# Offline planner: choice of engine for the early row sums, and the modelled length of the narrow own-pair pieces

A Trainium2 kernel in raw Bass, reviewed for correctness before it was run.

## The reference

~~~python
import numpy as np
import jax
import jax.numpy as jnp
def _softmax(x, axis=-1):
    return jax.nn.softmax(x, axis=axis)
def _gelu(x):
    return jax.nn.gelu(x, approximate=True)
def _silu(x):
    return jax.nn.silu(x)
def _sigmoid(x):
    return jax.nn.sigmoid(x)
def _layernorm(x, axis=-1, eps=1e-05):
    m = jnp.mean(x, axis=axis, keepdims=True)
    v = jnp.var(x, axis=axis, keepdims=True)
    return (x - m) / jnp.sqrt(v + eps)
def _scatter_add(tgt, idx, src, axis=0):
    return tgt.at[idx].add(src)
def _segment_sum(src, seg, n):
    return jax.ops.segment_sum(src, seg, n)
kernel_name = 'mk_dlrm_tower_d1_rec_r8_09a21f'
def setup_inputs(seed: int=0):
    np.random.seed(seed)
    _w = jnp.asarray
    def _rec_inputs():
        import jax
        import jax.numpy as jnp
        _tk = jax.random.key(seed)
        dense_ctx = jax.random.normal(jax.random.fold_in(_tk, 190), (1024, 16), jnp.float32)
        ids = jnp.stack([jax.random.randint(jax.random.fold_in(_tk, 200 + f), (1024,), 0, v, jnp.int32) for f, v in enumerate([1000, 1000, 12500, 1250, 125000, 125000, 1000, 1250, 125000, 1000, 12500, 12500, 1000, 1250, 1250, 1250, 12500, 12500, 1250, 1000, 1250, 12500, 12500, 1000, 1250, 1250, 12500, 1000, 1000, 1000, 1000, 1000])], axis=1)
        tbl_0 = 0.05 * jax.random.normal(jax.random.fold_in(_tk, 500 + 0), (1000, 64), jnp.float32)
        tbl_1 = 0.05 * jax.random.normal(jax.random.fold_in(_tk, 500 + 1), (1000, 64), jnp.float32)
        tbl_2 = 0.05 * jax.random.normal(jax.random.fold_in(_tk, 500 + 2), (12500, 64), jnp.float32)
        tbl_3 = 0.05 * jax.random.normal(jax.random.fold_in(_tk, 500 + 3), (1250, 64), jnp.float32)
        tbl_4 = 0.05 * jax.random.normal(jax.random.fold_in(_tk, 500 + 4), (125000, 64), jnp.float32)
        tbl_5 = 0.05 * jax.random.normal(jax.random.fold_in(_tk, 500 + 5), (125000, 64), jnp.float32)
        tbl_6 = 0.05 * jax.random.normal(jax.random.fold_in(_tk, 500 + 6), (1000, 64), jnp.float32)
        tbl_7 = 0.05 * jax.random.normal(jax.random.fold_in(_tk, 500 + 7), (1250, 64), jnp.float32)
        tbl_8 = 0.05 * jax.random.normal(jax.random.fold_in(_tk, 500 + 8), (125000, 64), jnp.float32)
        tbl_9 = 0.05 * jax.random.normal(jax.random.fold_in(_tk, 500 + 9), (1000, 64), jnp.float32)
        tbl_10 = 0.05 * jax.random.normal(jax.random.fold_in(_tk, 500 + 10), (12500, 64), jnp.float32)
        tbl_11 = 0.05 * jax.random.normal(jax.random.fold_in(_tk, 500 + 11), (12500, 64), jnp.float32)
        tbl_12 = 0.05 * jax.random.normal(jax.random.fold_in(_tk, 500 + 12), (1000, 64), jnp.float32)
        tbl_13 = 0.05 * jax.random.normal(jax.random.fold_in(_tk, 500 + 13), (1250, 64), jnp.float32)
        tbl_14 = 0.05 * jax.random.normal(jax.random.fold_in(_tk, 500 + 14), (1250, 64), jnp.float32)
        tbl_15 = 0.05 * jax.random.normal(jax.random.fold_in(_tk, 500 + 15), (1250, 64), jnp.float32)
        tbl_16 = 0.05 * jax.random.normal(jax.random.fold_in(_tk, 500 + 16), (12500, 64), jnp.float32)
        tbl_17 = 0.05 * jax.random.normal(jax.random.fold_in(_tk, 500 + 17), (12500, 64), jnp.float32)
        tbl_18 = 0.05 * jax.random.normal(jax.random.fold_in(_tk, 500 + 18), (1250, 64), jnp.float32)
        tbl_19 = 0.05 * jax.random.normal(jax.random.fold_in(_tk, 500 + 19), (1000, 64), jnp.float32)
        tbl_20 = 0.05 * jax.random.normal(jax.random.fold_in(_tk, 500 + 20), (1250, 64), jnp.float32)
        tbl_21 = 0.05 * jax.random.normal(jax.random.fold_in(_tk, 500 + 21), (12500, 64), jnp.float32)
        tbl_22 = 0.05 * jax.random.normal(jax.random.fold_in(_tk, 500 + 22), (12500, 64), jnp.float32)
        tbl_23 = 0.05 * jax.random.normal(jax.random.fold_in(_tk, 500 + 23), (1000, 64), jnp.float32)
        tbl_24 = 0.05 * jax.random.normal(jax.random.fold_in(_tk, 500 + 24), (1250, 64), jnp.float32)
        tbl_25 = 0.05 * jax.random.normal(jax.random.fold_in(_tk, 500 + 25), (1250, 64), jnp.float32)
        tbl_26 = 0.05 * jax.random.normal(jax.random.fold_in(_tk, 500 + 26), (12500, 64), jnp.float32)
        tbl_27 = 0.05 * jax.random.normal(jax.random.fold_in(_tk, 500 + 27), (1000, 64), jnp.float32)
        tbl_28 = 0.05 * jax.random.normal(jax.random.fold_in(_tk, 500 + 28), (1000, 64), jnp.float32)
        tbl_29 = 0.05 * jax.random.normal(jax.random.fold_in(_tk, 500 + 29), (1000, 64), jnp.float32)
        tbl_30 = 0.05 * jax.random.normal(jax.random.fold_in(_tk, 500 + 30), (1000, 64), jnp.float32)
        tbl_31 = 0.05 * jax.random.normal(jax.random.fold_in(_tk, 500 + 31), (1000, 64), jnp.float32)
        _rk = jax.random.fold_in(_tk, 7)
        W_top1 = 0.0441942 * jax.random.normal(jax.random.fold_in(_tk, 801), (512, 512), jnp.float32)
        W_top2 = 0.0441942 * jax.random.normal(jax.random.fold_in(_tk, 802), (512, 256), jnp.float32)
        W_top3 = 0.0625 * jax.random.normal(jax.random.fold_in(_tk, 803), (256, 1), jnp.float32)
        b_top1 = jnp.zeros((512,), jnp.float32)
        b_top2 = jnp.zeros((256,), jnp.float32)
        return (dense_ctx, ids, tbl_0, tbl_1, tbl_2, tbl_3, tbl_4, tbl_5, tbl_6, tbl_7, tbl_8, tbl_9, tbl_10, tbl_11, tbl_12, tbl_13, tbl_14, tbl_15, tbl_16, tbl_17, tbl_18, tbl_19, tbl_20, tbl_21, tbl_22, tbl_23, tbl_24, tbl_25, tbl_26, tbl_27, tbl_28, tbl_29, tbl_30, tbl_31, W_top1, b_top1, W_top2, b_top2, W_top3)
    dense_ctx, ids, tbl_0, tbl_1, tbl_2, tbl_3, tbl_4, tbl_5, tbl_6, tbl_7, tbl_8, tbl_9, tbl_10, tbl_11, tbl_12, tbl_13, tbl_14, tbl_15, tbl_16, tbl_17, tbl_18, tbl_19, tbl_20, tbl_21, tbl_22, tbl_23, tbl_24, tbl_25, tbl_26, tbl_27, tbl_28, tbl_29, tbl_30, tbl_31, W_top1, b_top1, W_top2, b_top2, W_top3 = _rec_inputs()
    def _L0_rec_setup():
        import jax, jax.numpy as jnp
        import numpy as np
        key = jax.random.key(seed)
        k1, k2 = jax.random.split(key)
        B, F, D = (512, 32, 64)
        P = F * (F - 1) // 2
        x = jax.random.normal(k1, (B, F, D), dtype=jnp.float32)
        W = jax.random.normal(k2, (P, D, D), dtype=jnp.float32) * (1.0 / np.sqrt(D))
        return {'x': x, 'W': W}
    _L0_rec_all = _L0_rec_setup()
    _L0_rec_in = {k: v for k, v in _L0_rec_all.items() if k in ('W',)}
    del _L0_rec_all
    return {'dense_ctx': dense_ctx, 'ids': ids, 'tbl_0': tbl_0, 'tbl_1': tbl_1, 'tbl_2': tbl_2, 'tbl_3': tbl_3, 'tbl_4': tbl_4, 'tbl_5': tbl_5, 'tbl_6': tbl_6, 'tbl_7': tbl_7, 'tbl_8': tbl_8, 'tbl_9': tbl_9, 'tbl_10': tbl_10, 'tbl_11': tbl_11, 'tbl_12': tbl_12, 'tbl_13': tbl_13, 'tbl_14': tbl_14, 'tbl_15': tbl_15, 'tbl_16': tbl_16, 'tbl_17': tbl_17, 'tbl_18': tbl_18, 'tbl_19': tbl_19, 'tbl_20': tbl_20, 'tbl_21': tbl_21, 'tbl_22': tbl_22, 'tbl_23': tbl_23, 'tbl_24': tbl_24, 'tbl_25': tbl_25, 'tbl_26': tbl_26, 'tbl_27': tbl_27, 'tbl_28': tbl_28, 'tbl_29': tbl_29, 'tbl_30': tbl_30, 'tbl_31': tbl_31, 'W_top1': W_top1, 'b_top1': b_top1, 'W_top2': W_top2, 'b_top2': b_top2, 'W_top3': W_top3, 'L0_rec_W': _L0_rec_in['W']}
def reference(dense_ctx, ids, tbl_0, tbl_1, tbl_2, tbl_3, tbl_4, tbl_5, tbl_6, tbl_7, tbl_8, tbl_9, tbl_10, tbl_11, tbl_12, tbl_13, tbl_14, tbl_15, tbl_16, tbl_17, tbl_18, tbl_19, tbl_20, tbl_21, tbl_22, tbl_23, tbl_24, tbl_25, tbl_26, tbl_27, tbl_28, tbl_29, tbl_30, tbl_31, W_top1, b_top1, W_top2, b_top2, W_top3, L0_rec_W):
    import jax
    import jax.numpy as jnp
    def _L0_rec_ref(x, W):
        import jax, jax.numpy as jnp
        import numpy as np
        F = x.shape[1]
        idx_i, idx_j = np.triu_indices(F, k=1)
        xi = x[:, idx_i, :]
        xj = x[:, idx_j, :]
        left = jnp.einsum('bpd,pde->bpe', xi, W)
        out = jnp.sum(left * xj, axis=-1)
        return out
    e = jnp.stack([tbl_0[ids[:, 0]], tbl_1[ids[:, 1]], tbl_2[ids[:, 2]], tbl_3[ids[:, 3]], tbl_4[ids[:, 4]], tbl_5[ids[:, 5]], tbl_6[ids[:, 6]], tbl_7[ids[:, 7]], tbl_8[ids[:, 8]], tbl_9[ids[:, 9]], tbl_10[ids[:, 10]], tbl_11[ids[:, 11]], tbl_12[ids[:, 12]], tbl_13[ids[:, 13]], tbl_14[ids[:, 14]], tbl_15[ids[:, 15]], tbl_16[ids[:, 16]], tbl_17[ids[:, 17]], tbl_18[ids[:, 18]], tbl_19[ids[:, 19]], tbl_20[ids[:, 20]], tbl_21[ids[:, 21]], tbl_22[ids[:, 22]], tbl_23[ids[:, 23]], tbl_24[ids[:, 24]], tbl_25[ids[:, 25]], tbl_26[ids[:, 26]], tbl_27[ids[:, 27]], tbl_28[ids[:, 28]], tbl_29[ids[:, 29]], tbl_30[ids[:, 30]], tbl_31[ids[:, 31]]], axis=1)
    z = _L0_rec_ref(e, L0_rec_W)
    z = z.reshape(z.shape[0], -1)
    h = jnp.concatenate([z, dense_ctx], axis=1)
    h = jnp.maximum(h @ W_top1 + b_top1, 0.0)
    h = jnp.maximum(h @ W_top2 + b_top2, 0.0)
    y = h @ W_top3
    return y
_drawn_inputs = setup_inputs
def setup_inputs(seed=0):
    import zlib
    import numpy as np
    out = dict(_drawn_inputs(seed))
    spreads = {'b_top1': (0.0, 0.1), 'b_top2': (0.0, 0.1)}
    factors = {}
    for name, (base, spread) in spreads.items():
        noise = np.random.default_rng([zlib.crc32(name.encode()), seed]).standard_normal(out[name].shape)
        drawn = base * np.exp(spread * noise) if base else spread * noise
        out[name] = jnp.asarray(drawn.astype(out[name].dtype))
    for name, factor in factors.items():
        out[name] = (out[name] * factor).astype(out[name].dtype)
    return out
~~~

## The kernel before

This version passed the check below.

Parts that the change does not touch are left out, as marked.

~~~python
from contextlib import ExitStack
import numpy as np
import concourse.bass as bass
from concourse import mybir
ALU = mybir.AluOpType
ACT = mybir.ActivationFunctionType
AX = mybir.AxisListType
F32 = mybir.dt.float32
P = 128
B = 1024
F = 32
D = 64
FP = F // 2
BANK = 512
QB = 256
QUARTERS = B // QB
QT = QB // P
TILES = B // P
NPAIR = F * (F - 1) // 2
NCTX = 16
UNITS = [(0, 1), (1, 1), (2, 2), (4, 2), (6, 2)]
LAST = QUARTERS - 1
CHUNKS = 4
SUMS = 64
H1, H2 = 512, 256
MLP_SUMS = H1 // P + H2 // P + 1
RING = 3
LAG = 2
TURN = 4
COLUMN_PRODS = 6
ROW_PRODS = 5
BATCHES = {0: [1, 1, 1, 1, 1, 1, 1, 1, 2, 2, 2, 2], 1: [2, 2, 2, 2, 2, 2, 4]}
MLP_STAGES = [("zT", 0), ("layer1", 0), ("layer1", 1), ("layer1", 2), ("layer1", 3), ("layer2", 0), ("layer2", 1), ("layer3", 0)]
MLP_APART = 6
X_WAIT, MLP_WAIT, LATER = 14, 20, 2
WORK, NARROW, OWN, SUM, SET, TRANSPOSE, LAYER, SWITCH, RELOAD = 0.87, 1.2, 1.85, 0.215, 0.15, 0.12, 1.72, 0.1, 0.12
MULTIPLY, ROWSUM_DVE, ROWSUM_ACT, ROWSUM_POOL, COPY, RELU, SIGNAL = 1.23, 1.23, 3.9, 4.8, 0.6, 0.47, 0.12
GATHER, LANDING, W_FIRST, W_PAIR = 2.5, 9.5, 6.0, 0.1
ACT_SLACK, DVE_SLACK, MARGIN, NEAR, LAST_LEAD, POOL_AFTER = 1.5, 0.6, 1.0, 0.3, 0.04, 4.0
def first_pair(i):
    return sum(F - 1 - a for a in range(i))
def pair(i, j):
    return first_pair(i) + j - i - 1
def w_base(m):
    return sum(F - 2 * a for a in range(m))
W_COLUMNS = w_base(FP)
def row_chunks(m):
    return [] if m > 10 else {3: [12, 8], 2: [12, 7], 1: [12, 8], 0: [12, 7]}.get(m, [12])
def column_groups(m):
    return [k for k in range(m + 1, FP) if not any(c <= k < c + 4 for c in row_chunks(m))]
ROW_UNITS = [(m, c) for m in range(FP - 1, -1, -1) for c in row_chunks(m)]
def make_parts():
    parts, single = [], None
    for m in range(FP - 1, -1, -1):
        ks = column_groups(m)
        if m % 8 == 0:
            parts.append(m)
        if len(ks) % 2:
            if single is None:
                single = (m, ks[-1])
            else:
                parts.append((single, (m, ks[-1])))
                single = None
            ks = ks[:-1]
        parts += [((m, k), (m, k + 1)) for k in reversed(ks[::2])]
    return parts
PARTS = make_parts()
OWN_PARTS = [a for a, x in enumerate(PARTS) if isinstance(x, int)]
def make_work():
    columns, rows = [], []
    for u, (first, tiles) in enumerate(UNITS):
        if tiles == QT:
            columns += [("own" if a in OWN_PARTS else "columns", u, (a,)) for a in range(len(PARTS))]
        else:
            plain = [a for a in range(len(PARTS)) if a not in OWN_PARTS]
            columns += [("columns", u, (a, b)) for a, b in zip(plain[::2], plain[1::2])] + [("own", u, tuple(OWN_PARTS))]
        for m in range(FP - 1, -1, -1):
            rows += [("rows", u, first + t, m, c) for c in row_chunks(m) for t in range(tiles)]
    return columns, rows
def until(pieces):
    return [sum(x[1] <= u for x in pieces) for u in range(len(UNITS))]
def width(u):
    return P * UNITS[u][1]
def quarter(u):
    return UNITS[u][0] // QT
def last_unit(q):
    return max(u for u in range(len(UNITS)) if quarter(u) == q)
def before(u):
    return last_unit(quarter(u) - 2) if quarter(u) >= 2 else None
def least_field(x):
    if x[0] == "rows":
        return x[3]
    return min(m for a in x[2] for m in (fields_of(PARTS[a])))
def fields_of(part):
    return range(part, part + 8) if isinstance(part, int) else [m for m, k in part]
def z_row(v):
    return 32 * (v % 4) + 2 * (v % SUMS // 4)
def w1_rows():
    index = np.zeros((P, CHUNKS), np.int32)
    for a, part in enumerate(PARTS):
        if a in OWN_PARTS:
            for g in range(4):
                for r in (0, 1):
                    m = part + 2 * g + 1 - r
                    index[z_row(2 * a + g // 2) + r, g % 2] = pair(2 * m, 2 * m + 1)
            continue
        for half, (m, k) in enumerate(part):
            for odd in (0, 1):
                for j in (0, 1):
                    index[z_row(2 * a + odd) + j, half] = pair(2 * m + odd, 2 * k + j)
    of = np.zeros(2 * P, np.int32)
    for n, (m, c) in enumerate(ROW_UNITS):
        for odd in (0, 1):
            for j in range(8):
                of[16 * n + 8 * odd + j] = pair(2 * m + odd, 2 * c + j)
    of[2 * P - NCTX:] = NPAIR + np.arange(NCTX)
    index[:, 2:] = of.reshape(2, P).T
    return index
def make_batches():
    batches = []
    for u in range(len(UNITS)):
        m = FP
        for n in BATCHES.get(u, [2] * (FP // 2)):
            batches.append((u, list(range(m - 1, m - 1 - n, -1))))
            m -= n
    return batches
def make_sums(work):
    return [(w, p, o, 2 * a + o) for w, x in enumerate(work) if x[0] != "rows" for p, a in enumerate(x[2]) for o in (0, 1)]
class Order:
    def __init__(self):
        self.columns, self.rows = make_work()
        self.columns_until, self.rows_until = until(self.columns), until(self.rows)
        self.batches = make_batches()
        self.plan, self.work = [], []
        self.pe = self.dve = self.act = self.pool = self.bank = 0.0
        self.fill, self.held, self.x_work = None, False, 0
        self.end = []
        self.left = [0.0] * RING
        self.column_work, self.row_work, self.waiting = [], [], []
        self.row_end, self.sum_end, self.z_end = {}, {}, {}
        self.turns = self.batch = 0
        self.x_ready = {}
        self.mlp, self.stage, self.mlp_ready, self.mlp_work = 0, 0, 0.0, -99
        self.w_ready, t = {}, W_FIRST
        for m in range(FP - 1, -1, -1):
            t += (2 * (F - 1 - 2 * m) - 1) * W_PAIR
            self.w_ready[m] = t
    def unit_of(self, n):
        return self.columns[min(n, len(self.columns) - 1)][1]
    def done(self, u):
        return len(self.column_work) >= self.columns_until[u] and len(self.row_work) >= self.rows_until[u]
    def landed(self, u, m):
        first, tiles = UNITS[u]
        begin, v = GATHER * FP * first, before(u)
        if v is not None:
            if not self.done(v):
                return None
            begin = max(begin, max(e for e, x in zip(self.end, self.work) if x[1] <= v))
        return begin + GATHER * tiles * (FP - m) + LANDING
    def on_pe(self, what, begin, length):
        late = begin > self.pe + 0.01
        self.pe = max(begin, self.pe) + (SWITCH if what != self.fill else RELOAD if late else 0) + length
        self.fill = what
    def on_act(self, length):
        self.act = max(self.act, self.pe + SIGNAL) + length
        return self.act
    def by_act(self, n):
        self.act = max(self.act, self.end[self.row_work[n]] + SIGNAL) + ROWSUM_ACT
        self.row_end[n] = self.act
        self.plan += [("rowsum0", self.row_work[n]), ("rowsum1", self.row_work[n])]
    def by_dve(self, n):
        self.dve = max(self.dve, self.end[self.row_work[n]] + SIGNAL) + ROWSUM_DVE
        self.row_end[n] = self.dve
        self.plan.append(("rowsum", self.row_work[n]))
    def by_pool(self, n):
        self.pool = max(self.pool, self.end[self.row_work[n]] + SIGNAL) + ROWSUM_POOL
        self.row_end[n] = self.pool
        self.plan.append(("poolsum", self.row_work[n]))
    def sum_rows(self, now, limit):
        gathered = self.landed(len(UNITS) - 1, 0)
        while self.waiting:
            ready = self.end[self.row_work[self.waiting[0]]] + SIGNAL
            if max(self.act, ready) <= now + ACT_SLACK:
                self.by_act(self.waiting.pop(0))
            elif gathered is not None and max(self.pool, gathered - POOL_AFTER, ready) <= now + ACT_SLACK:
                self.by_pool(self.waiting.pop(0))
            elif max(self.dve, ready) + ROWSUM_DVE <= limit + DVE_SLACK:
                self.by_dve(self.waiting.pop(0))
            else:
                return
    def force_rows(self):
        n = self.waiting.pop(0)
        ready = self.end[self.row_work[n]] + SIGNAL
        (self.by_dve if max(self.dve, ready) + ROWSUM_DVE <= max(self.act, ready) + ROWSUM_ACT else self.by_act)(n)
    def x_candidate(self):
        if self.batch < len(self.batches) and not self.held:
            q, fields = self.batches[self.batch]
            rows = self.landed(q, fields[-1])
            if rows is not None:
                return max(rows, self.bank) + SIGNAL
        return None
    def sum_candidate(self):
        n = TURN * self.turns
        if n + TURN > len(self.column_work) or self.end[self.column_work[n + TURN - 1]] + SIGNAL > self.pe + NEAR:
            return None
        u = self.unit_of(n)
        return max(self.pe, self.z_end[u - 1] + SIGNAL) if u and n == self.columns_until[u - 1] else self.pe
    def mlp_candidate(self):
        q = self.mlp
        if q > LAST or q == LAST and self.stage:
            return None
        what, n = MLP_STAGES[self.stage]
        if what == "zT":
            rows = self.rows_until[last_unit(q)]
            if len(self.row_work) < rows or any(r < rows for r in self.waiting):
                return None
            ready = max(self.row_end[r] for r in range(rows))
        elif (what, n) == ("layer1", 0):
            if last_unit(q) not in self.z_end:
                return None
            ready = max(self.z_end[last_unit(q)], self.mlp_ready)
        else:
            ready = self.mlp_ready
        if n % 2 == 0 and what != "zT":
            if len(self.work) - self.mlp_work < MLP_APART:
                return None
            ready = max(ready, self.bank)
        return max(ready + SIGNAL + NEAR, self.pe)
    def column_candidate(self):
        n = len(self.column_work)
        if n == len(self.columns) or n >= COLUMN_PRODS and n - COLUMN_PRODS not in self.sum_end:
            return None
        x = self.columns[n]
        ready = self.x_ready.get((x[1], least_field(x)))
        if ready is None:
            return None
        ready = max(ready, self.left[len(self.work) % RING]) + SIGNAL
        return max([self.pe, ready] + [self.w_ready[m] for a in x[2] for m in fields_of(PARTS[a])])
    def row_candidate(self):
        n = len(self.row_work)
        if n == len(self.rows):
            return None
        u, m = self.rows[n][1], self.rows[n][3]
        if (u, m) not in self.x_ready or u > self.unit_of(len(self.column_work)) + 1:
            return None
        if quarter(u) - 2 >= self.mlp and self.stage == 0:
            return None
        ready = max(self.x_ready[u, m], self.left[len(self.work) % RING]) + SIGNAL
        if n >= ROW_PRODS:
            if n - ROW_PRODS not in self.row_end:
                return None
            ready = max(ready, self.row_end[n - ROW_PRODS] - WORK)
        return max(self.pe, ready, self.w_ready[m])
    def take_x(self, begin):
        q, fields = self.batches[self.batch]
        self.on_pe("x", begin, SET + UNITS[q][1] * len(fields) * TRANSPOSE)
        self.plan.append(("x", self.batch))
        self.bank = self.on_act(COPY)
        for m in fields:
            self.x_ready[q, m] = self.bank
        self.batch += 1
    def take_sum(self, begin):
        self.on_pe("sum", begin, 2 * TURN * SUM)
        for n in range(TURN * self.turns, TURN * (self.turns + 1)):
            self.plan.append(("sum", n))
            self.sum_end[n] = self.pe
        self.turns += 1
        u = self.unit_of(n)
        if n + 1 == self.columns_until[u]:
            self.z_end[u] = self.on_act(COPY)
    def take_mlp(self, begin):
        what, n = MLP_STAGES[self.stage]
        self.on_pe("x", begin, {"zT": SET + 4 * TRANSPOSE, "layer3": LAYER / 2}.get(what, LAYER))
        self.plan.append((what, self.mlp if what == "zT" else (self.mlp, n)))
        self.held = what not in ("zT", "layer3") and n % 2 == 0
        if not self.held:
            self.bank = self.mlp_ready = self.on_act(COPY if what in ("zT", "layer3") else 2 * RELU)
            self.mlp_work = len(self.work)
        else:
            self.mlp_ready = self.pe
        self.stage += 1
        if self.stage == len(MLP_STAGES):
            self.mlp, self.stage = self.mlp + 1, 0
    def take_work(self, x, begin):
        narrow = x[0] != "rows" and UNITS[x[1]][1] < QT
        length = (2 * OWN if narrow else OWN) if x[0] == "own" else NARROW if narrow else WORK
        self.on_pe(x[0] == "own", begin, length)
        self.sum_rows(max(begin, self.pe - length), self.pe + SIGNAL)
        w, n = len(self.work), len(self.row_work)
        begin = max(self.dve, self.pe + SIGNAL)
        if x[0] == "rows" and n >= ROW_PRODS:
            begin = max(begin, self.row_end[n - ROW_PRODS])
        self.dve = begin + (2 if x[0] == "own" else 1.1 if narrow else 1) * MULTIPLY
        self.work.append(x)
        self.end.append(self.dve)
        self.left[w % RING] = self.dve
        self.plan.append(("work", w))
        if x[0] == "rows":
            self.waiting.append(n)
            self.row_work.append(w)
        else:
            self.column_work.append(w)
    def next(self):
        found = {"x": self.x_candidate(), "sum": self.sum_candidate(), "mlp": self.mlp_candidate(),
                 "row": self.row_candidate(), "column": self.column_candidate()}
        found = {what: begin for what, begin in found.items() if begin is not None}
        if not found:
            if self.waiting:
                self.force_rows()
                return True
            return False
        delay = {what: begin + (MARGIN if what == "x" else 0) for what, begin in found.items()}
        soon = max(self.pe + NEAR / 2, min(delay.values()) + NEAR / 6)
        found = {what: begin for what, begin in found.items() if delay[what] <= soon}
        work = "row" in found or "column" in found
        if work and self.fill not in ("sum", "x"):
            if len(self.work) - self.x_work < X_WAIT and self.batches[self.batch % len(self.batches)][0] >= LATER:
                found.pop("x", None)
            if len(self.work) - self.mlp_work < MLP_WAIT:
                found.pop("mlp", None)
        if "x" in found:
            self.take_x(found["x"])
            self.x_work = len(self.work)
        elif "sum" in found:
            self.take_sum(found["sum"])
        elif "mlp" in found:
            self.take_mlp(found["mlp"])
        else:
            ahead = len(self.row_work) / len(self.rows) - len(self.column_work) / len(self.columns)
            lead = LAST_LEAD if len(self.row_work) >= self.rows_until[-2] else 0
            if "row" in found and ("column" not in found or ahead <= lead):
                self.take_work(self.rows[len(self.row_work)], found["row"])
            else:
                self.take_work(self.columns[len(self.column_work)], found["column"])
        return True
def make_plan():
    order = Order()
    while order.next():
        pass
    plan, last = order.plan, LAST
    if ("zT", last) not in plan:
        plan.append(("zT", last))
    plan.append(("early", last))
    plan += [("sum", n) for n in range(TURN * order.turns, len(order.columns))]
    plan += [("layer1", (last, n)) for n in range(4)] + [("layer2", (last, n)) for n in range(2)] + [("layer3", (last, 0))]
    own = min(w for w, x in enumerate(order.work) if x[0] == "own")
    for n in (0, 1):
        plan.insert(plan.index(("work", own - 3 * (2 - n))), ("wT", n))
    return plan, order.work, order.batches
def dlrm_tower(nc, dense_ctx, ids, tables, W, W1, b1, W2, b2, W3, w1_index, out):
    plan, work, batches = make_plan()
    ctx = ExitStack()
    with ctx:
        def sb(name, shape, dt=F32):
            return ctx.enter_context(nc.sbuf_tensor(name, shape, dt))
        def sem(name):
            return ctx.enter_context(nc.semaphore(name))
        ids_sb = sb("ids_sb", [P, TILES, F], mybir.dt.int32)
        w1_index_sb = sb("w1_index_sb", [P, CHUNKS], mybir.dt.int32)
        rows = sb("rows", [P, 2 * QT, F * D])
        w_sb = sb("w_sb", [P, W_COLUMNS, D])
        X = sb("X", [P, 2 * FP, QB])
        column_products = sb("column_products", [P, COLUMN_PRODS, 2, BANK])
        row_products = sb("row_products", [P, ROW_PRODS, 2, BANK])
        ident = sb("ident", [P, P])
        ones_window = sb("ones_window", [P, 62])
        z_nat = sb("z_nat", [P, 2 * QT, 2 * P])
        z = sb("z", [P, CHUNKS, QB])
        h1 = sb("h1", [P, H1 // P, QB])
        h2 = sb("h2", [P, H2 // P, QB])
        y = sb("y", [1, QB])
        w1_sb = sb("w1_sb", [P, CHUNKS, H1])
        w2_sb = sb("w2_sb", [P, H1 // P, H2])
        w3_sb = sb("w3_sb", [P, H2 // P])
        b1_sb = sb("b1_sb", [P, H1 // P])
        b2_sb = sb("b2_sb", [P, H2 // P])
        left = ctx.enter_context(nc.psum_tensor("left", [P, RING, 2, BANK], F32))
        turned = ctx.enter_context(nc.psum_tensor("turned", [P, BANK], F32))
        z_sum = ctx.enter_context(nc.psum_tensor("z_sum", [P, BANK], F32))
        ids_loaded = sem("ids_loaded")
        index_loaded = sem("index_loaded")
        context_loaded = [sem(f"context_loaded{b}") for b in (0, 1)]
        w1_loaded = sem("w1_loaded")
        mlp_loaded = sem("mlp_loaded")
        w_loaded = [sem(f"w_loaded{m}") for m in range(FP)]
        rows_gathered = [[sem(f"rows_gathered{u}_{m}") for m in range(FP)] for u in range(len(UNITS))]
        ident_zeroed = sem("ident_zeroed")
        ident_ready = sem("ident_ready")
        window_ready = sem("window_ready")
        transposed = sem("transposed")
        copied = sem("copied")
        projected = sem("projected")
        multiplied = sem("multiplied")
        dve_summed = sem("dve_summed")
        act_summed = sem("act_summed")
        pool_summed = sem("pool_summed")
        halved = sem("halved")
        summed = sem("summed")
        z_copied = sem("z_copied")
        layer_summed = sem("layer_summed")
        layer_copied = sem("layer_copied")
        y_stored = sem("y_stored")
        slot, freed = {}, []
        turn, turn_freed = {}, []
        copies = {}
        for what, n in plan:
            if what == "work":
                slot[what, n] = len(freed)
                freed.append((multiplied, n + 1))
            elif what in ("x", "zT", "wT"):
                turn[what, n] = len(turn_freed)
                copies[what, n] = len(copies) + 1
                turn_freed.append((copied, len(copies)))
            elif what == "early":
                for piece in (0, 1):
                    slot[what, piece] = len(freed)
                    freed.append((layer_copied, MLP_SUMS * n + 2 * piece + 2))
            elif (what, n) == ("layer2", (LAST, 0)):
                slot["layer2"] = len(freed)
                freed.append((layer_copied, MLP_SUMS * n[0] + 6))
            elif what in ("layer1", "layer2") and n[0] < LAST and n[1] % 2 == 0 or what == "layer3":
                turn[what, n] = len(turn_freed)
                turn_freed.append((layer_copied, MLP_SUMS * n[0] + {"layer1": n[1] + 2, "layer2": 6, "layer3": 7}[what]))
        def claim(eng, n):
            if n >= RING:
                eng.wait_ge(*freed[n - RING])
            return n % RING
        def claim_turned(eng, n):
            if n:
                eng.wait_ge(*turn_freed[n - 1])
        x_ready = {(q, m): copies["x", n] for n, (q, fields) in enumerate(batches) for m in fields}
        columns_before, rows_before = [], []
        for x in work:
            n = len(columns_before)
            columns_before.append(sum(a[0] != "rows" for a in work[:n]))
            rows_before.append(sum(a[0] == "rows" for a in work[:n]))
        row_work = [w for w, x in enumerate(work) if x[0] == "rows"]
        column_work = [w for w, x in enumerate(work) if x[0] != "rows"]
        columns_until, rows_until = until([work[w] for w in column_work]), until([work[w] for w in row_work])
        sums = make_sums(work)
        sums_until = [sum(a <= w for a, p, o, v in sums) for w in column_work]
        dve_sums = [n for what, n in plan if what == "rowsum"]
        act_sums = [n for what, n in plan if what == "rowsum1"]
        pool_sums = [n for what, n in plan if what == "poolsum"]
        work_until = [max(w + 1 for w, x in enumerate(work) if x[1] <= u) for u in range(len(UNITS))]
        def wait_row_sums(eng, n):
            last = row_work[n - 1]
            for by, pieces in ((dve_summed, dve_sums), (act_summed, act_sums), (pool_summed, pool_sums)):
                done = sum(w <= last for w in pieces)
                if done:
                    eng.wait_ge(by, done)
        def z_nat_free(eng, u):
            if before(u) is not None:
                eng.wait_ge(transposed, copies["zT", quarter(before(u))])
        def place(u):
            first, tiles = UNITS[u]
            column = first % QT * P
            return quarter(u) % 2 * FP, slice(column, column + P * tiles)
        block = ctx.enter_context(nc.Block())
        @block.sync
        def _(sp):
            sp.dma_start(ids_sb[:, :, :], ids.rearrange("(t p) f -> p t f", p=P)).then_inc(ids_loaded, 16)
            for m in range(FP - 1, -1, -1):
                for i in (2 * m, 2 * m + 1):
                    if i < F - 1:
                        a, pairs, odd = first_pair(i), F - 1 - i, i % 2
                        column = w_base(m) + 1 + odd
                        sp.dma_start(w_sb[D * odd:D * odd + D, column:column + pairs, :],
                                     W[a:a + pairs].rearrange("p d e -> d p e")).then_inc(w_loaded[m], 16)
                if m == FP // 2:
                    sp.dma_start(w1_index_sb[:, :], w1_index).then_inc(index_loaded, 16)
            context = dense_ctx.rearrange("(q t p) f -> q p t f", p=P, t=QT)
            for q in (0, 1):
                sp.dma_start(z_nat[:, QT * q:QT * (q + 1), 2 * P - NCTX:], context[q]).then_inc(context_loaded[q], 16)
            sp.dma_start(w2_sb[:, :, :], W2.rearrange("(c p) n -> p c n", p=P)).then_inc(mlp_loaded, 16)
            with nc.allow_non_contiguous_dma(reason="a few hundred words"):
                sp.dma_start(w3_sb[:, :], W3.rearrange("(c p) n -> p (c n)", p=P)).then_inc(mlp_loaded, 16)
                sp.dma_start(b1_sb[:, :], b1.rearrange("(c p) -> p c", p=P)).then_inc(mlp_loaded, 16)
                sp.dma_start(b2_sb[:, :], b2.rearrange("(c p) -> p c", p=P)).then_inc(mlp_loaded, 16)
            for q in range(QUARTERS):
                sp.wait_ge(layer_copied, MLP_SUMS * (q + 1))
# ... lines 482 to 487 left out
        def _(pool):
# ... lines 489 to 493 left out
            for u, (first, tiles) in enumerate(UNITS):
                if before(u) is not None:
                    pool.wait_ge(multiplied, work_until[before(u)])
                if u == 2:
# ... lines 498 to 529 left out
        def _(dve):
# ... lines 531 to 534 left out
            def multiply(w):
                dve.wait_ge(projected, w + 1)
                x, s = work[w], slot["work", w] % RING
                if x[0] != "rows":
# ... lines 539 to 543 left out
                    for p, part in enumerate(PARTS[a] for a in x[2]):
                        columns = slice(2 * span * p, 2 * span * (p + 1))
                        to, of = column_products[:, a % COLUMN_PRODS, :, columns], left[:, s, :, columns]
                        if x[0] == "own":
                            for r in (0, 1):
                                rows_of, n = slice(D * r, D * r + D), base + part + 1 - r
                                by = X[rows_of, n:n + 7:2, of_batch]
                                if p == 0 and len(x[2]) == 1:
                                    ins = nc.vector.tensor_tensor(to[rows_of].rearrange("p o (g b) -> p (o g) b", b=span),
                                                                  of[rows_of].rearrange("p o (g b) -> p (o g) b", b=span),
# ... lines 554 to 559 left out
                        else:
                            (m, k), (m2, k2) = part
                            n = base + k
                            if k == k2 and len(x[2]) == 1:
                                ins = nc.vector.tensor_tensor(to.rearrange("p o (g b) -> p (o g) b", b=span),
                                                              of.rearrange("p o (g b) -> p (o g) b", b=span),
# ... lines 566 to 601 left out
        @block.scalar
        def _(act):
            def copy_x(n):
                u, fields = batches[n]
                act.wait_ge(transposed, copies["x", n])
                if before(u) is not None:
                    act.wait_ge(multiplied, work_until[before(u)])
                base, of_batch = place(u)
                a, b = fields[-1], fields[0] + 1
                ins = nc.scalar.activation(X[:, base + a:base + b, of_batch],
                                           turned[:, 0:width(u) * (b - a)].rearrange("p (k b) -> p k b", b=width(u)), ACT.Copy)
                ins.then_inc(copied, 1)
            def copy_wT(n):
                act.wait_ge(transposed, copies["wT", n])
                for i, m in enumerate(range(15 - 8 * n, 7 - 8 * n, -2)):
                    ins = nc.scalar.activation(w_sb[D:P, w_base(m) + 1, :], turned[0:D, D * i:D * (i + 1)], ACT.Copy)
                ins.then_inc(copied, 1)
            def row_sum(w, o):
                x, n = work[w], rows_before[w]
                act.wait_ge(multiplied, w + 1)
                z_nat_free(act, x[1])
                for j in range(8):
                    tile, column = x[2] % (2 * QT), 16 * ROW_UNITS.index(x[3:5]) + 8 * o + j
# ... lines 625 to 628 left out
            def z_free(q):
                if q:
                    act.wait_ge(layer_summed, MLP_SUMS * (q - 1) + H1 // P)
            def copy_z_sum(u):
                act.wait_ge(summed, SUMS * (u + 1))
                z_free(quarter(u))
                base, of_batch = place(u)
                nc.scalar.activation(z[:, 0:2, of_batch], z_sum[:, 0:2 * width(u)].rearrange("p (c b) -> p c b", b=width(u)),
                                     ACT.Copy).then_inc(z_copied, 1)
            def copy_zT(q):
                act.wait_ge(transposed, copies["zT", q])
                z_free(q)
                nc.scalar.activation(z[:, 2:4, :], turned[:, :].rearrange("p (c b) -> p c b", b=QB),
                                     ACT.Copy).then_inc(copied, 1)
            def relu(what, q, n):
                act.wait_ge(mlp_loaded, 64)
                if what == "layer1":
                    bank = left[:, slot["early", n // 2] % RING, n % 2, 0:QB] if q == QUARTERS - 1 else turned[:, n % 2 * QB:n % 2 * QB + QB]
# ... lines 647 to 650 left out
                if q < QUARTERS - 1:
                    sums += 1 - n % 2
                act.wait_ge(layer_summed, MLP_SUMS * q + sums)
                nc.scalar.activation(to[:, n, :], bank, ACT.Relu, bias=bias[:, n:n + 1]).then_inc(layer_copied, 1)
            for what, n in plan:
# ... lines 656 to 659 left out
                elif what in ("rowsum0", "rowsum1"):
                    row_sum(n, what == "rowsum1")
                elif what == "sum" and n + 1 in columns_until:
                    copy_z_sum(columns_until.index(n + 1))
                elif what == "zT":
                    copy_zT(n)
                elif what in ("layer1", "layer2") and n[1] % 2:
                    relu(what, n[0], n[1] - 1)
                    relu(what, *n)
                elif what == "layer3":
                    act.wait_ge(layer_summed, MLP_SUMS * (n[0] + 1))
                    if n[0]:
                        act.wait_ge(y_stored, 16 * n[0])
                    nc.scalar.activation(y[:, :], turned[0:1, 0:QB], ACT.Copy).then_inc(layer_copied, 1)
        @block.tensor
        def _(pe):
            def transpose_x(n):
                u, fields = batches[n]
                first, tiles = UNITS[u]
                if n == 0:
                    pe.wait_ge(ident_ready, 1)
                for m in fields:
                    pe.wait_ge(rows_gathered[u][m], 16 * 2 * tiles)
                claim_turned(pe, turn["x", n])
                for m in fields:
                    for t in range(tiles):
                        column = width(u) * (m - fields[-1]) + P * t
                        ins = nc.tensor.transpose(turned[:, column:column + P],
                                                  rows[:, (first + t) % (2 * QT), 2 * D * m:2 * D * (m + 1)], ident[:, :])
# ... lines 689 to 737 left out
            def reduce(n):
                u = work[column_work[n]][1]
                begin, span = 0 if n == 0 else sums_until[n - 1], width(u)
                if n == 0:
                    pe.wait_ge(window_ready, 3)
                pe.wait_ge(multiplied, column_work[n] + 1)
                if begin == SUMS * u and u:
                    pe.wait_ge(z_copied, u)
                for i in range(begin, sums_until[n]):
                    w, p, o, v = sums[i]
                    r, t = v % 4, v // 4
# ... lines 749 to 752 left out
            def layer1(q, n, chunks, begins, ends):
# ... lines 754 to 758 left out
                if q == QUARTERS - 1:
                    use = slot["early", n // 2]
                    bank = left[:, claim(pe, use) if begins and n % 2 == 0 else use % RING, n % 2, 0:QB]
                else:
                    if n % 2 == 0:
                        claim_turned(pe, turn["layer1", (q, n)])
                    bank = turned[:, n % 2 * QB:n % 2 * QB + QB]
                for c in chunks:
                    ins = nc.tensor.matmul(bank, w1_sb[:, c, n * P:(n + 1) * P], z[:, c, :],
                                           start=(begins and c == chunks[0]), stop=(ends and c == chunks[-1]))
                if ends:
                    ins.then_inc(layer_summed, 1)
            def layer2(q, n):
                if n and q == QUARTERS - 1:
                    return
                halves = (0, 1) if q == QUARTERS - 1 else (n,)
# ... lines 775 to 797 left out
            for what, n in plan:
# ... lines 799 to 808 left out
                elif what == "early":
                    for i in range(H1 // P):
                        layer1(n, i, [2, 3], True, False)
                elif what == "layer1":
                    layer1(*n, *(([0, 1], False, True) if n[0] == LAST else ([2, 3, 0, 1], True, True)))
                elif what == "layer2":
                    layer2(*n)
                elif what == "layer3":
                    layer3(n[0])
def kernel(**inputs):
    import concourse.bacc as _bacc
    from concourse.bass_utils import run_bass_kernel_spmd as _run
    nc = _bacc.Bacc("TRN2", target_bir_lowering=False, num_devices=1)
    arrays = {}
    def given(name, a):
        a = np.ascontiguousarray(a)
        arrays[f"in_{name}_dram"] = a
        return nc.dram_tensor(f"in_{name}_dram", a.shape, mybir.dt.from_np(a.dtype), kind="ExternalInput").ap()
# ... lines 827 to 830 left out
    out = nc.dram_tensor("out_0_dram", (B, 1), F32, kind="ExternalOutput").ap()
# ... lines 832 to 835 left out
~~~

## The change

The kernel's instruction order is computed in Python by `Order`, which models the engines' clocks. The change keeps a long ScalarE row sum from starting just before a batch of transposed embeddings of the first two units is due, because ScalarE must copy that batch out of PSUM promptly. Such a sum goes to VectorE when it has room, or waits. The modelled TensorE time of an own-pair piece in a narrow unit also drops from `2 * OWN` to `1.3 * OWN`, so that the plan follows the machine more closely.

~~~diff
--- before.py
+++ after.py
@@ -175,13 +175,19 @@
     def by_pool(self, n):
         self.pool = max(self.pool, self.end[self.row_work[n]] + SIGNAL) + ROWSUM_POOL
         self.row_end[n] = self.pool
         self.plan.append(("poolsum", self.row_work[n]))
+    def copy_expected(self, begin):
+        if self.batch == len(self.batches):
+            return False
+        u, fields = self.batches[self.batch]
+        landed = self.landed(u, fields[-1])
+        return u < LATER and begin < landed + SIGNAL < begin + ROWSUM_ACT
     def sum_rows(self, now, limit):
         gathered = self.landed(len(UNITS) - 1, 0)
         while self.waiting:
             ready = self.end[self.row_work[self.waiting[0]]] + SIGNAL
-            if max(self.act, ready) <= now + ACT_SLACK:
+            if max(self.act, ready) <= now + ACT_SLACK and not self.copy_expected(max(self.act, ready)):
                 self.by_act(self.waiting.pop(0))
             elif gathered is not None and max(self.pool, gathered - POOL_AFTER, ready) <= now + ACT_SLACK:
                 self.by_pool(self.waiting.pop(0))
             elif max(self.dve, ready) + ROWSUM_DVE <= limit + DVE_SLACK:
@@ -282,9 +288,9 @@
         if self.stage == len(MLP_STAGES):
             self.mlp, self.stage = self.mlp + 1, 0
     def take_work(self, x, begin):
         narrow = x[0] != "rows" and UNITS[x[1]][1] < QT
-        length = (2 * OWN if narrow else OWN) if x[0] == "own" else NARROW if narrow else WORK
+        length = (1.3 * OWN if narrow else OWN) if x[0] == "own" else NARROW if narrow else WORK
         self.on_pe(x[0] == "own", begin, length)
         self.sum_rows(max(begin, self.pe - length), self.pe + SIGNAL)
         w, n = len(self.work), len(self.row_work)
         begin = max(self.dve, self.pe + SIGNAL)
~~~

## The check

The check is the build for the chip, then a run in the instruction-level simulator with its race detector on. The run must end, and the outputs must be finite and agree with the reference within bounds. The ways it can end:

A. it passes
B. a data race: two accesses to the same memory (SBUF, PSUM or DRAM) that nothing orders, a PSUM bank conflict among them
C. a semaphore race: a wait that different increments can meet, or an increment or clear that is not ordered with a wait and can change what the wait sees
D. deadlock or hang: instructions wait on each other for ever, whether the build finds the cycle, the simulator stops, or the run times out
E. NaN or inf turns up in an output or on the way
F. wrong values: finite, but they differ from the reference by more than the check allows
G. a read of memory that was never written or still holds another tile's data, or an access out of bounds
H. the build refuses the kernel: no space, an operand or instruction that the hardware rules do not allow, or a check of the builder such as low-precision accumulation
I. the chip stops the program with an error

## The review, before the run

Only the planner changes, and no emitted instruction is rewritten. The questions are whether the planner still runs, whether it still places every piece, and whether the emitted waits hold for any order it can produce.

**`copy_expected` itself.** `landed` returns None for unit 3 until unit 1 is done and for unit 4 until unit 2 is done. The sum `landed + SIGNAL` stands behind `u < LATER and`. Units 0 and 1 have `before(u)` None, so their landing time is always a number. The end of `batches` is tested first. No TypeError or IndexError is possible there.

**Row sums per engine.** `waiting` is still popped only from the front, so `dve_sums`, `act_sums` and `pool_sums` each rise in `w`. That is what `done = sum(w <= last for w in pieces)` needs. A count of zero is skipped by `if done`. The counts are rebuilt from the new plan.

**`row_products`, five slots.** `row_candidate` returns None until `n - ROW_PRODS` is in `row_end`. The sum that frees a slot therefore precedes the row that reuses it in the plan. A deferred sum stalls rows but cannot be overtaken.

**Pool sums.** They need `gathered is not None`, hence `done(2)`. While a batch of unit 0 or 1 is pending this is false, so a refused ScalarE sum goes to VectorE or waits. Every piece on which the last gathers wait is already in the plan before any pool sum.

**PSUM.** `left` slots and `turned` turns are renumbered from the plan through `freed` and `turn_freed`, and `claim` waits on the previous user. The two `wT` entries land 6 and 3 pieces before the first own piece. That piece is the last column piece of unit 0, before any MLP stage can hold `turned`. `z_sum` is guarded by `pe.wait_ge(z_copied, u)`.

**X and rows.** X copies of units 3 and 4 wait on `work_until[before(u)]`, which is recomputed. The new condition no longer applies by then.

**z across quarters.** `copy_z_sum` of unit 2 waits for four layer1 sums of quarter 0, and `sum_candidate` does not check that they are planned. Quarter 0's MLP opens when the rows of units 0 and 1 are summed. Its stages need about 6 to 8 pieces each, while unit 2 has 62 pieces (32 column, 30 row). Deferral ends once unit 2's batches are next, so a delay of a few pieces leaves ample room.

**Premature end of planning, the least trusted place.** `next` returns False when nothing is found and nothing waits. The final `plan +=` would then name columns that do not exist. Until the last X batch lands, some later batch is nearly always a candidate, so the early stalls added here cannot end the plan. When no candidate is left, `force_rows` acts.

In the tail there are 128 column pieces and 120 row pieces. `LAST_LEAD` lets the last row go at about column 122. Column 123 is the wide own piece, with 2.46 of DVE time.

After column 125, column 126 needs column 120 in `sum_end`. That turn waits for column 123, whose end plus `SIGNAL` lies beyond `pe + NEAR`. What remains is `zT` of the last quarter. The last row's sum, about 3.9 on ScalarE or 4.8 on the pool, finishes after column 125 on TensorE. `zT` is therefore still unplanned, moves `pe` forward and releases the turn.

For plain columns bound by VectorE, the arithmetic is 0.12 + 0.12 (`RELOAD`) + 0.87 + 0.3 = 1.41 against 1.35, so the turn is found. This tail is not changed by the edit, only shifted in time.

**Cycles.** Each wait on TensorE, VectorE and ScalarE refers to an earlier plan entry or to a load. A different but complete plan does not create a cycle.

**Numerics.** A few sums of 64 fp32 products change engine, which is only a rounding difference. Shapes, indices and uninitialised reads are untouched, since each row unit still gets exactly one summing engine.

Chances: A 90%, B 2%, C 1%, D 3%, E 0.5%, F 1%, G 1%, H 1%, I 0.5%.

Forecast: A

## The result

The version passed the check.

## An earlier try

An earlier version of this change deadlocked:

~~~text
DeadlockException: Deadlock detected!
simulate(): machine quiescent with 14 timeline(s) still parked — deadlock:
  core 0 I-1821: parked on SemWait { wait: SyncWait { sync_type: semaphore, id: 207, ant_name: Some("projected"), wait_mode: sem_ge_imm, wait_value: Some(169), wait_reg: None }, receive_overhead_ns: 11 }
  core 0 I-2827: parked on SemWait { wait: SyncWait { sync_type: semaphore, id: 215, ant_name: Some("layer_summed"), wait_mode: sem_ge_imm, wait_value: Some(11), wait_reg: None }, receive_overhead_ns: 8 }
  core 0 I-2829: parked on DeviceAcquire { device: Engine { engine: Activation, component: WAIT_STAGE }, role: OTHER, parts: DeviceParts { mask: 65535, mode: 0 } }
  core 0 I-5273: parked on DeviceAcquire { device: Engine { engine: PE, component: WAIT_STAGE }, role: OTHER, parts: DeviceParts { mask: 65535, mode: 0 } }
  core 0 I-5273: parked on SemWait { wait: SyncWait { sync_type: semaphore, id: 216, ant_name: Some("layer_copied"), wait_mode: sem_ge_imm, wait_value: Some(9), wait_reg: None }, receive_overhead_ns: 29 }
  core 0 I-5274: parked on DeviceAcquire { device: Engine { engine: PE, component: WAIT_STAGE }, role: OTHER, parts: DeviceParts { mask: 65535, mode: 0 } }
[cut]
~~~

From that version to this one:

~~~diff
--- before.py
+++ after.py
@@ -175,19 +175,19 @@
     def by_pool(self, n):
         self.pool = max(self.pool, self.end[self.row_work[n]] + SIGNAL) + ROWSUM_POOL
         self.row_end[n] = self.pool
         self.plan.append(("poolsum", self.row_work[n]))
     def copy_expected(self, begin):
         if self.batch == len(self.batches):
             return False
         u, fields = self.batches[self.batch]
         landed = self.landed(u, fields[-1])
-        return landed is not None and begin < landed + SIGNAL < begin + ROWSUM_ACT
+        return u < LATER and begin < landed + SIGNAL < begin + ROWSUM_ACT
     def sum_rows(self, now, limit):
         gathered = self.landed(len(UNITS) - 1, 0)
         while self.waiting:
             ready = self.end[self.row_work[self.waiting[0]]] + SIGNAL
             if max(self.act, ready) <= now + ACT_SLACK and not self.copy_expected(max(self.act, ready)):
                 self.by_act(self.waiting.pop(0))
             elif gathered is not None and max(self.pool, gathered - POOL_AFTER, ready) <= now + ACT_SLACK:
                 self.by_pool(self.waiting.pop(0))
             elif max(self.dve, ready) + ROWSUM_DVE <= limit + DVE_SLACK:
~~~

## Which parts matter

Each of these was run through the same check:

- the change without its part at lines 183 to 183 (from `if max(self.act, ready) <= now + ACT_SLACK:`) of the kernel before: passed the check
- the change without its part at lines 286 to 286 (from `length = (2 * OWN if narrow else OWN) if x[0] == "own" else NARROW if `) of the kernel before: passed the check

## Why

**What changed in the emitted program.** Only the order of the plan and the choice of summing engine can change. Semaphore counts, `left` slots and turns of `turned` are derived from the plan afterwards through `freed` and `turn_freed`, so they follow any new order. Each row piece still gets exactly one `rowsum`, `poolsum` or `rowsum0`/`rowsum1` pair, because it enters `waiting` once and each pop makes one such entry.

**The place that decides.** `copy_z_sum(u)` calls `z_free(quarter(u))`, which waits on `layer_summed, MLP_SUMS * (q - 1) + H1 // P`. For unit 3, which is quarter 2, that is 7 + 4 = 11, meaning all four layer1 sums of quarter 1. Nothing in `sum_candidate` checks that those layer1 entries are already planned. Their place depends on timing in `Order`, not on a rule.

**The earlier try shows the failure.** It differs from this version in one line, the `return` of `copy_expected`, so that line decides.

- In ScalarE's program, `copy_z_sum` of unit 3 came before the relus of layer1 (1, 0) and (1, 1). ScalarE parked there on `layer_summed` ≥ 11.
- The same value in `relu` for (1, 2) is excluded. The first two relus would then have run, and `layer_copied` would have reached 9.
- `copy_zT(2)` is excluded too, since it is planned after quarter 1's MLP.
- In TensorE's program, layer1 (1, 0) and (1, 1) come first, then a claim of `turned` waiting for `layer_copied` ≥ 9 (7 + 0 + 2), and layer1 (1, 2) and (1, 3) only after it.

TensorE, at the claim, waits for relus that stand behind ScalarE's parked copy. ScalarE waits for sums that stand behind TensorE's parked claim. The wait on `projected` ≥ 169 is VectorE, starved of piece 168.

**Why that order arose.** The printed values fit rows falling behind columns. ScalarE had passed `summed` ≥ 256, so all 96 column pieces of units 0 to 3 were done. Of the 168 projected pieces, at most 72 were then rows, where an even share would be about 81.

A refused ScalarE sum can leave the front of `waiting` in place. That stalls rows through `n - ROW_PRODS not in self.row_end` and keeps `zT` from being found. Columns are gated by their own sums (`sum_end`), not by row sums.

**Why this version holds.** With `u < LATER`, the new condition can refuse a sum only while a batch of unit 0 or 1 is next. Rows need `x_ready`, so it can defer only rows of units 0 and 1. Once unit 2's batches are next, the first branch of `sum_rows` is the old rule again.

The planner still has no rule against the same hazard at units 2, 3 and 4. At unit 2, `z_free(1)` needs 4 layer1 sums of quarter 0. Unit 2 has 32 column pieces to run first, and the run passed.

**None.** `landed` returns None for unit 3 until unit 1 is done, and for unit 4 until unit 2 is done. `u < LATER and` stands before the addition, and for units 0 and 1 `before(u)` is None, so the value is a number. Putting the comparison first could add None to a number while planning (not run).

**Row slots.** `row_candidate` demands the older sum in `row_end`, so the sum precedes the reuse of its slot in the plan.

**The parts.** Without the new condition in `sum_rows` the kernel passed, and without `1.3 * OWN` it passed. Neither half is needed by the other for correctness.

**Not settled.** The plans are not printed. The exact pieces that slipped, whether layer1 (1, 2) or an x batch made the parked claim, and how much room the passing plan has before a copy of `z_sum` would overtake its layer1 entries are all unknown.

## On a chip

Each engine's order is fixed before the run and the waits between engines are semaphores, so a chip whose times differ from the planner's constants would still run the same order on each engine; this rests on the code. Whether `1.3 * OWN` or the deferral matches real times or gains speed is left open, and nothing shown settles it.

## The review in hindsight

The forecast was right. The step that counted was the finding that "Deferral ends once unit 2's batches are next", together with the notice that `sum_candidate` does not check the layer1 sums behind `z_free`.

Two steps were weak. "A different but complete plan does not create a cycle" is false: the earlier try deadlocked on `z_free` by the order of its plan, not by a missing piece. The sentence before it, "Each wait on TensorE, VectorE and ScalarE refers to an earlier plan entry or to a load", assumes what the review's own paragraph on z had just put in doubt.

That paragraph looked only at unit 2. Unit 3 against quarter 1 (`layer_summed` ≥ 11) is where the earlier try broke. The least trust went to a premature end of planning, though `z_free` in `copy_z_sum` was a wait whose order no rule of the planner guarantees.

## What to carry to other kernels

When a planner emits in-order programs for several engines, list every emitted wait and check that the planner has a rule placing its producer earlier. Where only modelled timing places it, any change of heuristic or constant can turn a passing plan into a deadlock. Here the scope of one condition decided it: deferring sums for all units hung, and deferring them for the first two passed.
